# A change to a kernel

A Trainium2 kernel in Tile. Each change is traced through the code before it is run; then its result is given, and at the end why.

## The inputs

From the reference program:

~~~python
kernel_name = 'mk_conv_preact_d2_conv_nhwc96_29db72'
~~~

The reference program's inputs, by name, type and shape:

~~~text
x: float32 [1, 64, 64, 96]
L0_conv_in_proj_w: float32 [96, 384]
L0_conv_conv_w: float32 [192, 1, 3, 3]
L0_conv_conv_b: float32 [192]
L0_conv_x_proj_w: float32 [192, 38]
L0_conv_dt_proj_w: float32 [6, 192]
L0_conv_dt_proj_b: float32 [192]
L0_conv_A_log: float32 [192, 16]
L0_conv_D_skip: float32 [192]
L0_conv_out_proj_w: float32 [192, 96]
L0_conv_ln_g: float32 [192]
L0_conv_ln_b: float32 [192]
L1_conv_W_in: float32 [384, 96]
L1_conv_conv_w: float32 [192, 3]
L1_conv_conv_b: float32 [192]
L1_conv_W_x: float32 [38, 192]
L1_conv_W_dt: float32 [192, 6]
L1_conv_b_dt: float32 [192]
L1_conv_A_log: float32 [192, 16]
L1_conv_D: float32 [192]
L1_conv_W_out: float32 [96, 192]
~~~

## The kernel

This version passes the check below. Parts that the changes do not touch are left out, as marked.

~~~python
# ... lines 1 to 3 stand in the diff
import concourse.tile as tile
from concourse import mybir
from concourse._compat import with_exitstack
from concourse.masks import make_identity
F32 = mybir.dt.float32
BF16 = mybir.dt.bfloat16
AF = mybir.ActivationFunctionType
ALU = mybir.AluOpType
PSUM = bass.MemoryType.PSUM
DRAM = bass.MemoryType.DRAM
H = W = 64
L = H * W
C = 96
DI = 192
NS = 16
R = 6
E = R + 2 * NS
P = 128
HALF = DI - P
GRP = 3
NB = 512
NCH = L // NB
CH = 1024
NSC = L // CH
GN_EPS = 1e-5
LN_EPS = 1e-5
UNITS = ([(n,) for n in range(NS)], [(n, n + NS // 2) for n in range(NS // 2)])
A_COL = (0, NS)
# ... lines 32 to 39 stand in the diff
    cheb, poly = np.polynomial.chebyshev, np.polynomial.polynomial
    nodes = np.cos((np.arange(degree + 1) + 0.5) * np.pi / (degree + 1))
    at = (nodes + 1) / 2
    in_x = cheb.cheb2poly(cheb.chebfit(nodes, np.log1p(at) / at, degree))
    out = np.zeros(1)
    for a in in_x[::-1]:
        out = poly.polyadd(poly.polymul(out, [-1.0, 2.0]), [a])
    return [float(a) for a in out]
LOG1P = _log1p_coefficients()
WCLASS = ((0, 1, 160), (1, 2, 80), (2, 4, 56), (4, 16, 32))
DIRS = 4
WT = 192
WIN = WCLASS[0][2]
GONE = -105.0
def _log1p_quadratics(degree=8):
    cheb, poly = np.polynomial.chebyshev, np.polynomial.polynomial
    nodes = np.cos((np.arange(degree + 1) + 0.5) * np.pi / (degree + 1))
    at = (nodes + 1) / 2
    in_x = cheb.cheb2poly(cheb.chebfit(nodes, np.log1p(at) / at, degree))
# ... lines 59 to 65 left out
def free(ap, *dims, at=0):
    return bass.AP(ap.tensor, ap.offset + at, [list(ap.ap[0]), *(list(d) for d in dims)])
def window_classes(t):
    found, at = [], 0
    for lo, hi, steps in WCLASS:
        hi = min(hi, NS // (1 + t))
        found.append((lo, hi - lo, steps, at))
        at += (hi - lo) * DIRS * steps
    return found, at
def reverse(ap):
    part, (step, n) = ap.ap
    return bass.AP(ap.tensor, ap.offset + (n - 1) * step, [list(part), [-step, n]])
def group_norm_scale(nc, sb, ps, grp, stats, name):
    mv = sb.tile([C, 2], F32, name=f"mv_{name}")
    nc.vector.bn_aggr(mv, stats)
# ... lines 81 to 92 left out
def load_layer(nc, sb, vec, w_z, w_x, dt_w, w_out, name):
    lay = {}
    lay["vec"] = sb.tile([P, NVEC], F32, name=f"vec_{name}")
    nc.sync.dma_start(lay["vec"], vec)
    lay["A"] = sb.tile([P, NVEC - ALOG], F32, name=f"A_{name}")
    nc.scalar.activation(lay["A"], lay["vec"][:, ALOG:], AF.Exp)
    nc.vector.tensor_scalar(lay["A"], lay["A"], -1.0, None, ALU.mult)
    lay["w_z"] = sb.tile([C, 2, P], F32, name=f"wz_{name}")
    nc.scalar.dma_start(lay["w_z"], w_z)
    lay["dt_w"] = sb.tile([R, 2, P], F32, name=f"dtw_{name}")
    nc.scalar.dma_start(lay["dt_w"], dt_w)
    for key, src, n in (("w_x", w_x, E), ("w_out", w_out, C)):
        lay[key] = [
            sb.tile([P, n], F32, name=f"{key}0_{name}"),
            sb.tile([HALF, n], F32, name=f"{key}1_{name}"),
        ]
        nc.sync.dma_start(lay[key][0], src[0:P])
        nc.sync.dma_start(lay[key][1], src[P:DI])
    return lay
def load_layer1(nc, sb, vec, w_z, w_x, dt_w, w_out):
    lay = {}
    lay["vec"] = sb.tile([P, NG, 3], F32, name="vec_1")
    lay["A"] = sb.tile([P, NG, NJ], F32, name="A_1")
    raw = sb.tile([P, NG, E], F32, name="w_x_raw")
    lay["w_out"] = sb.tile([P, NG, C], F32, name="w_out_1")
    for hf in range(2):
        half = slice(hf * HALF, (hf + 1) * HALF)
        for to, src in ((raw, w_x), (lay["w_out"], w_out)):
            nc.sync.dma_start(to[half], src.rearrange("(g p) e -> p g e", g=NG))
        for g in range(NG):
            rows = slice(g * HALF, (g + 1) * HALF) if g < 2 else half
            nc.sync.dma_start(
                lay["vec"][half, g, :],
                vec[rows, 0:6].rearrange("p (q t) -> p q t", t=2)[:, :, g // 2],
            )
            first = ALOG + (NS if g == 2 else hf * NJ)
            nc.sync.dma_start(lay["A"][half, g, :], vec[rows, first : first + NJ])
    nc.scalar.activation(lay["A"], lay["A"], AF.Exp)
# ... lines 131 to 144 stand in the diff
    nc.tensor.matmul(out, w[1], rhs1, start=False, stop=True)
def conv_in(nc, lay, u, sb, ps, w_in, conv_w, taps, shifted, dbl, name):
    wi = sb.tile([C, 2 * P], F32, name=f"wi_{name}")
    nc.sync.dma_start(wi, w_in)
    cw = sb.tile([C, taps, 2 * P], F32, name=f"cw_{name}")
    nc.scalar.dma_start(
        cw.rearrange("p k d -> p (k d)"),
        conv_w.rearrange("o k d -> o (k d)").to_broadcast([C, taps * 2 * P]),
    )
    for k in range(taps):
        nc.vector.tensor_mul(cw[:, k, :], cw[:, k, :], wi)
    for c in range(NCH):
        col = bass.ts(c, NB)
        for t in range(2):
            pc = ps.tile([P, NB], F32, tag="conv", bufs=3, name=f"pc_{name}_{c}_{t}")
# ... lines 160 to 164 left out
            nc.scalar.activation(
                u[:, t, col], pc, AF.Silu, bias=lay["vec"][:, CB + t : CB + t + 1]
            )
        pd = ps.tile([E, NB], F32, tag="dbl", bufs=2, name=f"pd_{name}_{c}")
        over_inner(nc, pd, lay["w_x"], u[:, 0, col], u[0:HALF, 1, col])
        nc.vector.tensor_copy(dbl[:, col], pd)
def make_dt(nc, tc, lay, t, dt, dbl_dram, name):
    bias = lay["vec"][:, DTB + t : DTB + t + 1]
    with tc.tile_pool(name=f"dt_{name}", bufs=2) as sb, tc.tile_pool(
        name=f"dtp_{name}", bufs=2, space=PSUM
    ) as ps:
        for c in range(NCH):
            col = bass.ts(c, NB)
            low = sb.tile([R, NB], F32, tag="low", name=f"low_{name}_{c}")
            nc.sync.dma_start(low, dbl_dram[0:R, col])
            pv = ps.tile([P, NB], F32, tag="pv", name=f"pv_{name}_{c}")
            nc.tensor.matmul(pv, lay["dt_w"][:, t, :], low, start=True, stop=True)
            e = sb.tile([P, NB], F32, tag="e", name=f"e_{name}_{c}")
            nc.scalar.activation(e, pv, AF.Abs, bias=bias)
            nc.scalar.activation(e, e, AF.Exp, scale=-1.0)
            nc.vector.tensor_scalar(dt[:, col], pv, bias, 0.0, ALU.add, ALU.max)
# ... lines 186 to 189 left out
            nc.vector.tensor_add(dt[:, col], dt[:, col], p)
def load_states(nc, out, dbl_dram, first, states, c):
    share = P // len(states)
    for i, n in enumerate(states):
        row = dbl_dram[first + n : first + n + 1, bass.ts(c, CH)]
        nc.sync.dma_start(out[i * share : (i + 1) * share, :], row.to_broadcast([share, CH]))
def scan_tile(nc, lay, t, dt, w, gates, dbl_dram, fold, gate_bias, y, pools, name):
    units = UNITS[t]
    for ui, states in enumerate(units):
        a = lay["A"][:, A_COL[t] + ui : A_COL[t] + ui + 1]
        tag = f"{name}_{ui}"
        b, cc, da = [], [], []
        for c in range(NSC):
            b.append(pools["B"].tile([P, CH], F32, tag="B", name=f"B_{tag}_{c}"))
            load_states(nc, b[c], dbl_dram, R, states, c)
            cc.append(pools["C"].tile([P, CH], F32, tag="C", name=f"C_{tag}_{c}"))
            load_states(nc, cc[c], dbl_dram, R + NS, states, c)
            da.append(pools["dA"].tile([P, CH], F32, tag="dA", name=f"dA_{tag}_{c}"))
            nc.scalar.activation(da[c], dt[:, bass.ts(c, CH)], AF.Exp, scale=a)
        for gi, (backward, cum) in enumerate(gates):
            start = ui == 0 and gi == 0
            stop = ui == len(units) - 1 and gi == len(gates) - 1
            carry = 0.0
            for c in range(NSC)[:: -1 if backward else 1]:
                col = bass.ts(c, CH)
                if gi == 0:
                    nc.vector.tensor_mul(b[c], b[c], w[:, col])
                if cum is None:
                    f, into = b[c], b[c]
                else:
                    into = pools["g"].tile([P, CH], F32, tag="g", name=f"g_{tag}_{gi}_{c}")
                    nc.scalar.activation(into, cum[:, col], AF.Sigmoid, scale=a, bias=gate_bias)
                    nc.vector.tensor_mul(into, into, b[c])
                    f = into
                h = pools["h"].tile([P, CH], F32, tag="h", name=f"h_{tag}_{gi}_{c}")
                if backward:
                    nc.vector.tensor_tensor_scan(
                        reverse(h), reverse(da[c]), reverse(f), carry, ALU.mult, ALU.add
                    )
                    carry = h[:, 0:1]
                else:
                    nc.vector.tensor_tensor_scan(h, da[c], f, carry, ALU.mult, ALU.add)
                    carry = h[:, CH - 1 : CH]
                nc.vector.tensor_mul(into, h, cc[c])
                for k in range(CH // NB):
                    nc.tensor.matmul(
                        y[:, c * CH + k * NB : c * CH + (k + 1) * NB],
                        fold[t], into[:, bass.ts(k, NB)], start=start, stop=stop,
                    )
def layer0_front(nc, tc, out, keep, k, x, xT_dram, name):
# ... lines 240 to 242 left out
    with tc.tile_pool(name=f"front{name}", bufs=1) as sb, tc.tile_pool(
        name=f"frontp{name}", bufs=1, space=PSUM
    ) as ps:
        xt = sb.tile([P, L // P, C], F32, name=f"xt{name}")
        for q in range(4):
            n = L // P // 4
# ... lines 249 to 253 left out
        xT = sb.tile([C, L], F32, name=f"xT{name}")
        stats = sb.tile([C, NCH, nc.vector.BN_STATS_DIM], F32, name=f"stats0{name}")
# ... lines 256 to 258 left out
                nc.tensor.transpose(pt[:, bass.ts(j, P)], xt[:, c * (NB // P) + j, :], k["ident"])
# ... lines 260 to 263 left out
        rows = NB // W
# ... lines 265 to 284 left out
def softplus(nc, sb, dt, pv, bias, k, shape, name):
    e, acc, q = (sb.tile([P, *shape], F32, tag=f"sp{n}", name=f"sp{n}_{name}") for n in "eaq")
    nc.scalar.activation(e, pv, AF.Abs, bias=bias)
    nc.scalar.activation(e, e, AF.Exp, scale=-1.0)
    nc.scalar.activation(dt, pv, AF.Relu, bias=bias)
    of = e
    for i, (_, b) in enumerate(LOG1P_Q):
# ... lines 292 to 295 left out
        of = acc
    nc.vector.scalar_tensor_tensor(dt, acc, LOG1P_S, dt, ALU.mult, ALU.add)
def windows(nc, tc, k, lay, uw, keep, dram, flag):
# ... lines 299 to 301 left out
    rows_dram = dram.tile([2, 2, n_col], F32, name="rows_dram")
    with tc.tile_pool(name="win", bufs=1) as sb, tc.tile_pool(
        name="winp", bufs=1, space=PSUM
    ) as ps:
# ... lines 306 to 315 left out
        for part in range(2):
            for shift, (found, _) in ((0, classes[0]), (NS // 2, classes[1])):
                for first, n, steps, at in found:
                    row = R + part * NS + shift + first
# ... lines 320 to 326 left out
        for t in range(2):
            found, n_col = classes[t]
            flat = {}
            for part, key in enumerate("BC"):
                flat[key] = sb.tile([P, n_col], F32, name=f"w{key}_{t}")
                for i in range(1 + t):
                    share = P // (1 + t)
# ... lines 334 to 339 left out
            for h in range(2):
                two = slice(2 * h, 2 * h + 2)
                pv = ps.tile([P, 2, WIN], F32, tag="wp", bufs=2, name=f"pvw_{t}_{h}")
# ... lines 343 to 353 left out
            da, g = (sb.tile([P, n_col], F32, tag=f"w{n}", name=f"w{n}_{t}") for n in ("da", "g"))
            ends = sb.tile([P, NS // (1 + t), DIRS], F32, name=f"ends_{t}")
            for func in (AF.Exp, AF.Sigmoid):
                for first, n, steps, at in found:
                    for i in range(n):
# ... lines 359 to 365 left out
                        else:
                            nc.scalar.activation(
                                free(g, *dims, at=at_i), cum[:, :, 0:steps], func,
                                scale=a, bias=k["gate_bias"],
# ... lines 370 to 381 left out
            nc.vector.tensor_mul(g, g, flat["B"])
            h = flat["B"]
            nc.vector.tensor_tensor_scan(h, da, g, 0.0, ALU.mult, ALU.add)
            nc.vector.tensor_mul(g, h, flat["C"])
# ... lines 386 to 399 left out
            if t == 1:
                both = y
# ... lines 402 to 417 left out
        nc.tensor.transpose(pf, worst, k["ident"])
# ... lines 419 to 422 left out
def add_windows(nc, v, ys):
    for t, y in enumerate(ys):
        at = t * L
        for d in range(DIRS):
            if d < 2:
                dims = ((-1, WT),) if d else ((1, WT),)
                src = free(y, (1, WT), at=d * WT)
            else:
                s = -1 if d == 3 else 1
                dims = (s, WT // H), (s * W, H)
                src = free(y, (H, WT // H), (1, H), at=d * WT)
            to = free(v, *dims, at=at + (L - 1 if d % 2 else 0))
            nc.vector.tensor_add(to, to, src)
def layer0_short(nc, tc, k, lay, x, w_in, conv_w, v, xT_dram, dram, keep, flag):
    with tc.tile_pool(name="a", bufs=1) as sb, tc.tile_pool(name="ap", bufs=1, space=PSUM) as ps:
# ... lines 438 to 440 left out
        rows, side = NB // W, WT // H
        for t in range(2):
# ... lines 443 to 450 left out
            for d in (2, 3):
                s = -1 if d == 3 else 1
                at = 2 * H * side - 1 if d == 3 else 0
# ... lines 454 to 457 left out
        for c in (0, NCH - 1, *range(1, NCH - 1)):
            col = bass.ts(c, NB)
# ... lines 460 to 478 left out
def layer0_general(nc, tc, k, lay, x, w_in, conv_w, u, xT_dram, dram, keep):
    dbl_rows = dram.tile([E, L], F32, name="dbl_rows")
    dbl_cols = dram.tile([E, L], F32, name="dbl_cols")
    with tc.tile_pool(name="a", bufs=1) as sb, tc.tile_pool(name="ap", bufs=1, space=PSUM) as ps:
        pad, norm = layer0_front(nc, tc, sb, keep, k, x, xT_dram, "g")
        rows = NB // W
        dbl = sb.tile([E, L], F32, name="dbl0")
# ... lines 486 to 492 left out
        nc.vector.tensor_copy(
            dblc.rearrange("p (w h) -> p w h", h=H), dbl.rearrange("p (h w) -> p w h", w=W)
        )
        nc.scalar.dma_start(dbl_cols, dblc)
    for t in range(2):
        with tc.tile_pool(name=f"seq{t}", bufs=5) as seq:
            def seq_tile(name):
                return seq.tile([P, L], F32, tag="seq", name=f"{name}_{t}")
            def cumulate(dt, name):
                cf, cb = seq_tile(f"cf{name}"), seq_tile(f"cb{name}")
                one = k["ones"][:, 0:1].to_broadcast([P, L])
# ... lines 504 to 513 left out
            with ExitStack() as st:
                pools = {
                    k: st.enter_context(tc.tile_pool(name=f"{k}_{t}", bufs=n))
                    for k, n in (("B", 4), ("C", 4), ("dA", 4), ("g", 1), ("h", 2))
                }
                yp = st.enter_context(tc.tile_pool(name=f"y_{t}", bufs=1, space=PSUM))
                y = yp.tile([P, L], F32, tag="y", name=f"yr_{t}")
                scan_tile(nc, lay, t, dt, w, gates, dbl_rows, k["fold"], k["gate_bias"], y, pools, f"r{t}")
                dtc, wc = seq_tile("dtc"), seq_tile("wc")
                for to, of in ((dtc, dt), (wc, w)):
                    nc.scalar.copy(
                        to.rearrange("p (w h) -> p w h", h=H), of.rearrange("p (h w) -> p w h", w=W)
                    )
                for c in range(NCH):
                    col = bass.ts(c, NB)
                    nc.vector.scalar_tensor_tensor(
                        u[:, t, col], u[:, t, col], k["d4"][:, t : t + 1], y[:, col], ALU.mult, ALU.add
                    )
                gates = cumulate(dtc, "c")
                y = yp.tile([P, L], F32, tag="y", name=f"yc_{t}")
                scan_tile(nc, lay, t, dtc, wc, gates, dbl_cols, k["fold"], k["gate_bias"], y, pools, f"c{t}")
                for c in range(NCH):
                    nw = NB // H
                    view = u[:, t, :].rearrange("p (h w) -> p w h", w=W)[:, bass.ts(c, nw), :]
                    nc.vector.tensor_add(
                        view, view, y[:, bass.ts(c, NB)].rearrange("p (w h) -> p w h", h=H)
                    )
    return norm
def layer0_out(nc, tc, k, lay, u, mean0, rstd0, xT_dram, x1, stats):
    with tc.tile_pool(name="e", bufs=2) as sb, tc.tile_pool(name="ep", bufs=2, space=PSUM) as ps:
# ... lines 544 to 546 left out
        for c in range(NCH):
            col = bass.ts(c, NB)
            pm = ps.tile([P, NB], F32, tag="pm", name=f"pm_{c}")
            over_inner(nc, pm, mones, u[:, 0, col], u[0:HALF, 1, col])
            sq = sb.tile([P, 2, NB], F32, tag="sq", name=f"sq_{c}")
            for t in range(2):
                nc.vector.tensor_sub(u[:, t, col], u[:, t, col], pm)
                nc.scalar.activation(sq[:, t, :], u[:, t, col], AF.Square)
            pq = ps.tile([P, NB], F32, tag="pq", name=f"pq_{c}")
            over_inner(nc, pq, mones, sq[:, 0, :], sq[0:HALF, 1, :])
# ... lines 557 to 559 left out
            for t in range(2):
                nc.vector.scalar_tensor_tensor(
                    u[:, t, col], u[:, t, col], gsc[t], sd, ALU.mult, ALU.mult
                )
        for c in range(NCH):
            col = bass.ts(c, NB)
            xc = sb.tile([C, NB], F32, tag="xc", name=f"xc_{c}")
            nc.sync.dma_start(xc, xT_dram[:, col])
            xn = sb.tile([C, NB], F32, tag="xn", name=f"xn_{c}")
            nc.vector.tensor_scalar(xn, xc, mean0, rstd0, ALU.subtract, ALU.mult)
            for t in range(2):
                pz = ps.tile([P, NB], F32, tag="pz", name=f"pz0_{c}_{t}")
                nc.tensor.matmul(pz, lay["w_z"][:, t, :], xn, start=True, stop=True)
                sz = sb.tile([P, NB], F32, tag="sz", name=f"sz0_{c}_{t}")
                nc.scalar.activation(sz, pz, AF.Silu)
                nc.vector.scalar_tensor_tensor(
                    u[:, t, col], u[:, t, col], bsc[t], sz, ALU.add, ALU.mult
                )
            po = ps.tile([C, NB], F32, tag="po", name=f"po0_{c}")
            over_inner(nc, po, lay["w_out"], u[:, 0, col], u[0:HALF, 1, col])
            nc.vector.tensor_add(x1[:, col], po, xc)
            nc.vector.bn_stats(stats[:, c, :], x1[:, col])
class Ordered:
    def __init__(self, of, tc, last=None):
        self.of, self.tc, self.engine, self.last = of, tc, last is not None, last or {}
    def __getattr__(self, name):
        it = getattr(self.of, name)
        if not self.engine:
            if name not in self.last:
                self.last[name] = Ordered(it, self.tc, {"": None})
            return self.last[name]
        if not callable(it):
            return it
        def call(*args, **kw):
            ins = it(*args, **kw)
            if self.last[""] is not None:
                self.tc.add_manual_dep(
                    ins.ins, self.last[""], mybir.DependencyInfo(
                        mybir.DependencyClass.NoSync, mybir.DependencyReason.DATA
                    ),
                    reason="program order",
                )
# ... lines 602 to 616 stand in the diff
        self.cw = tap_weights(nc, fix, w_in, conv_w, 3, f"1{g}")
        with tc.tile_pool(name=f"gn1{g}", bufs=1, space=PSUM) as ps:
            self.mean, self.rstd = group_norm_scale(nc, fix, ps, k["grp"], stats, f"1{g}")
        self.shift = fix.tile([C, 1], F32, name=f"shift1{g}")
        nc.vector.scalar_tensor_tensor(
            self.shift, self.mean, -1.0, self.rstd, ALU.mult, ALU.mult
        )
        self.diag = fix.tile([P, NG, P], F32, name=f"diag{g}")
        for i in range(NG):
            nc.vector.tensor_scalar(
# ... lines 627 to 649 stand in the diff
        return slice(hf * NB, (hf + 1) * NB)
    def by_group(self, c, name, taps, evict):
        for g in range(NG):
            ps = self.misc([P, NB], f"{name}{g}", c)
            for j, (w, x) in enumerate(taps):
                for hf in range(2):
                    self.nc.tensor.matmul(
                        ps[self.half(hf), :], w[:, g * HALF : (g + 1) * HALF],
                        x[:, self.tokens(hf)], start=(j == 0), stop=(j == len(taps) - 1),
                    )
            evict(g, slice(g * NB, (g + 1) * NB), ps)
            yield
    def front_u(self, c, of):
        nc, lay = self.nc, self.lay
        of["xn"] = xn = self.tile("xn", [C, CH + 2], "xn", c)
        back = 2 if c else 0
        if not c:
            nc.gpsimd.memset(xn[:, 0:2], 0.0)
            for hf in range(2):
                nc.vector.tensor_scalar(
                    xn[:, 2 + hf * NB : 2 + (hf + 1) * NB], self.x1[:, self.tokens(hf)],
                    self.mean, self.rstd, ALU.subtract, ALU.mult,
                )
        else:
            nc.scalar.activation(
                xn[:, 2 - back :], self.x1[:, c * CH - back : (c + 1) * CH], AF.Identity,
                scale=self.rstd, bias=self.shift,
            )
        of["u"] = u = self.tile("u", [P, CW], "u", c)
        yield
        yield from self.by_group(
            c, "pc", [(self.cw[:, j, :], xn[:, j : j + CH]) for j in range(3)],
            lambda g, col, ps: nc.scalar.activation(
                u[:, col], ps, AF.Identity, bias=lay["vec"][:, g, 0:1]
            ),
        )
    def front_z(self, c, of):
        of["sz"] = sz = self.tile("sz", [P, CW], "sz", c)
        w_z = self.lay["w_z"].rearrange("c t p -> c (t p)")
        yield from self.by_group(
            c, "pz", [(w_z, of["xn"][:, 2 : 2 + CH])],
            lambda g, col, ps: self.nc.scalar.copy(sz[:, col], ps),
        )
    def silu(self, *tiles):
        for a in tiles:
            self.nc.scalar.activation(a, a, AF.Silu)
    def front_dbl(self, c, of):
        nc, lay, u = self.nc, self.lay, of["u"]
        of["dbl"] = dbl = self.tile("dbl", [ROWS, CH], "dbl", c)
        for hf in range(2):
            ps = self.misc([ROWS, NB], f"pd{hf}", c)
            for g in range(NG):
                nc.tensor.matmul(
                    ps, lay["w_x"][self.half(hf), g, :], u[self.half(hf), g * NB : (g + 1) * NB],
                    start=(g == 0), stop=(g == NG - 1),
# ... lines 705 to 711 stand in the diff
        of["e"], of["dt"] = self.tile("sp", [P, CW], "e", c), self.tile("dt", [P, CW], "dt", c)
        def v_parts(g, col, ps):
# ... lines 714 to 780 stand in the diff
        )
    def keep_last(self, s):
        i = s % UNIT
# ... lines 784 to 808 stand in the diff
            po = self.misc([P, NB // P, C], f"po{hf}", c)
            half = self.half(hf)
            for j in range(NB // P):
                at = c * CH + hf * NB + j * P
                terms = [
                    (v[half, g * NB + j * P : g * NB + (j + 1) * P], lay["w_out"][half, g, :])
                    for g in range(NG)
                ] + [(self.x1[:, at : at + P], k["ident"][0:C, 0:C])]
                for i, (lhsT, rhs) in enumerate(terms):
                    nc.tensor.matmul(po[:, j, :], lhsT, rhs, start=(i == 0), stop=(i == NG))
                if j == 1:
                    yield
            ob = self.tile("ob", [P, NB // P, C], "ob", f"{c}_{hf}")
            nc.scalar.copy(ob, po)
            nc.sync.dma_start(
                self.out[c * CH + hf * NB : c * CH + (hf + 1) * NB].rearrange(
                    "(k p) d -> p k d", p=P
                ),
# ... lines 827 to 899 stand in the diff
    w_in1, w_z1, cw1, w_x1, dt_w1, w_out1, vec1, out,
):
    nc = tc.nc
    const = ctx.enter_context(tc.tile_pool(name="const", bufs=1))
    dram = ctx.enter_context(tc.tile_pool(name="dram", bufs=1, space=DRAM))
    k = {}
    k["ident"] = ident = const.tile([P, P], F32, name="ident")
    make_identity(nc, ident)
    both = const.tile([P, P], F32, name="both")
    nc.vector.tensor_copy(both, ident)
    nc.vector.tensor_add(both[:, 0:HALF], both[:, 0:HALF], ident[:, HALF:P])
    nc.vector.tensor_copy(both[:, HALF:P], both[:, 0:HALF])
    k["fold"] = (ident, both)
    k["grp"] = grp = const.tile([C, C], F32, name="grp")
    nc.gpsimd.memset(grp, 1.0)
    for sign, base in ((1, 0), (-1, GRP - 1)):
        nc.gpsimd.affine_select(
            out=grp, in_=grp, compare_op=ALU.is_ge, fill=0.0, base=base,
            pattern=[[-GRP * sign, C // GRP], [0, GRP]], channel_multiplier=sign,
        )
    k["ones"] = const.tile([P, P], F32, name="ones")
    nc.gpsimd.memset(k["ones"], 1.0)
    mones = const.tile([P, P], F32, name="mones")
    nc.gpsimd.memset(mones, 1.0 / DI)
    k["mones"] = (mones, mones[0:HALF, :])
    k["gate_bias"] = const.tile([P, 1], F32, name="gate_bias")
    nc.gpsimd.memset(k["gate_bias"], -float(np.log(np.float64(np.float32(1e-12)))))
    k["ln_eps"] = const.tile([P, 1], F32, name="ln_eps")
    nc.gpsimd.memset(k["ln_eps"], LN_EPS)
# ... lines 929 to 941 stand in the diff
    lay0 = load_layer(nc, const, vec0, w_z0, w_x0, dt_w0, w_out0, "0")
    lay1 = load_layer1(nc, const, vec1, w_z1, w_x1, dt_w1, w_out1)
# ... lines 944 to 950 stand in the diff
        g = "g" if general else ""
        with tc.tile_pool(name=f"one{g}", bufs=1) as one:
            x1 = one.tile([C, L], F32, name=f"x1{g}")
            stats = one.tile([C, NCH, nc.vector.BN_STATS_DIM], F32, name=f"stats1{g}")
            with tc.tile_pool(name=f"res{g}", bufs=1) as res:
                u = res.tile([P, 2, L], F32, name=f"u{g}")
                if general:
                    norm = layer0_general(
                        nc, tc, k, lay0, x, w_in0, cw0, u, xT_dram, dram, res
                    )
                else:
                    norm = layer0_short(
                        nc, tc, k, lay0, x, w_in0, cw0, u, xT_dram, dram, res, flag
# ... lines 964 to 970 stand in the diff
        run(True)
def _tiles(a):
    return np.concatenate([a[..., :P], a[..., P:], a[..., P:]], axis=-1)
def _vectors(conv_b, dt_b, d, g, b, a_log):
    columns = [_tiles(v).reshape(2, P).T for v in (conv_b, dt_b, d, g, b)]
    low, high = a_log[P:, : NS // 2], a_log[P:, NS // 2 :]
    return np.concatenate([*columns, a_log[:P], np.concatenate([low, high])], axis=1)
def kernel(**inputs):
    import concourse.bacc as _bacc
    from concourse.bass_utils import run_bass_kernel_spmd as _run
    i = {k: np.asarray(v) for k, v in inputs.items()}
    l0 = {k[len("L0_conv_") :]: v for k, v in i.items() if k.startswith("L0_conv_")}
    l1 = {k[len("L1_conv_") :]: v for k, v in i.items() if k.startswith("L1_conv_")}
    w_in1 = l1["W_in"].T
    none = l1["D"]
    arrays = {
        "x": i["x"].reshape(L, C),
        "w_in0": _tiles(l0["in_proj_w"][:, :DI]),
        "w_z0": _tiles(l0["in_proj_w"][:, DI:]).reshape(C, 2, P),
        "cw0": _tiles(l0["conv_w"].reshape(DI, 9).T)[None],
        "w_x0": l0["x_proj_w"],
        "dt_w0": _tiles(l0["dt_proj_w"]).reshape(R, 2, P),
# ... lines 993 to 996 left out
        "w_in1": _tiles(w_in1[:, :DI]),
        "w_z1": _tiles(w_in1[:, DI:]).reshape(C, 2, P),
        "cw1": _tiles(l1["conv_w"].T)[None],
        "w_x1": l1["W_x"].T,
        "dt_w1": _tiles(l1["W_dt"].T).reshape(R, 2, P),
# ... lines 1002 to 1006 left out
    args = [
        nc.dram_tensor(f"in_{k}", v.shape, mybir.dt.from_np(v.dtype), kind="ExternalInput").ap()
        for k, v in arrays.items()
    ]
    args.append(nc.dram_tensor("out_0", (L, C), F32, kind="ExternalOutput").ap())
# ... lines 1012 to 1014 left out
    return r.results[0]["out_0"].reshape(i["x"].shape)
~~~

## The check

Each version is built for the chip and then run in the instruction-level simulator with its race detector on. The run must end, and the outputs must be finite and agree with the reference within bounds. A version can fail by a data race, a semaphore race, a deadlock, NaN or inf, wrong values, a read of memory that it has not written, or a refusal by the build. The simulator fills memory that was never written with NaN and refuses most reads of bytes that still belong to an earlier tile. Tile gives a tile its slot at its first write; tiles of one tag take their slots in the order in which the code first writes them, while other ready work may be reordered; a deadlock over slots is found when the kernel is built. The race detector takes semaphore waits and drains, with what follows from them, as order. Queue order serves between TensorE's matmuls and transposes, except in the row-tile case below; on another engine it does not order a compute instruction's write after an earlier compute instruction's read, whatever the distance. It also counts as data races, when nothing orders them, two engines on one PSUM bank and 32-partition quadrant, reads included; two matmuls from different row tiles of one tiling mode into one bank and quadrant; and two Pool instructions in which different Q7 cores both read or both write the same 16 partitions, the cores being counted from each operand's start partition. A wait on an engine's compute instruction covers its earlier compute instructions. Most reads of SBUF or PSUM bytes last written under another tensor's name are refused, padding included.

## Change 1, to the kernel above

~~~diff
--- before.py
+++ after.py
@@ -1,3 +1,4 @@
+import itertools
 from contextlib import ExitStack
 import numpy as np
 import concourse.bass as bass
@@ -32,8 +33,8 @@
 NG, NJ = 3, NS // 2
 UNIT = NJ * NG
 CW = NG * NB
-B_ROWS, DT_ROW, C_ROW = 96, 96, 96 + R
-ROWS = C_ROW + NS
+BC_ROW = 32
+ROWS = BC_ROW + 2 * NS
 CB, DTB, DSK, LNG, LNB, ALOG = 0, 2, 4, 6, 8, 10
 NVEC = ALOG + NS + NS // 2
 def _log1p_coefficients(degree=9):
@@ -131,14 +132,12 @@
     nc.vector.tensor_scalar(lay["A"], lay["A"], -1.0, None, ALU.mult)
     lay["w_z"] = sb.tile([C, 2, P], F32, name="wz_1")
     nc.scalar.dma_start(lay["w_z"], w_z)
-    lay["dt_w"] = sb.tile([DT_ROW + R, 2, P], F32, name="dtw_1")
-    nc.scalar.dma_start(lay["dt_w"][DT_ROW:], dt_w)
+    lay["dt_w"] = sb.tile([R, 2, P], F32, name="dtw_1")
+    nc.scalar.dma_start(lay["dt_w"], dt_w)
     lay["w_x"] = wx = sb.tile([P, NG, ROWS], F32, name="w_x_1")
     nc.gpsimd.memset(wx, 0.0)
-    for copy in range(3):
-        nc.gpsimd.tensor_copy(wx[:, :, 32 * copy : 32 * copy + NS], raw[:, :, R : R + NS])
-    nc.gpsimd.tensor_copy(wx[:, :, DT_ROW : DT_ROW + R], raw[:, :, 0:R])
-    nc.gpsimd.tensor_copy(wx[:, :, C_ROW : C_ROW + NS], raw[:, :, R + NS : E])
+    nc.gpsimd.tensor_copy(wx[:, :, 0:R], raw[:, :, 0:R])
+    nc.gpsimd.tensor_copy(wx[:, :, BC_ROW:ROWS], raw[:, :, R:E])
     return lay
 def over_inner(nc, out, w, rhs0, rhs1):
     nc.tensor.matmul(out, w[0], rhs0, start=True, stop=False)
@@ -602,15 +601,17 @@
             self.last[""] = ins.ins.name
             return ins
         return call
+def together(*steps):
+    for _ in itertools.zip_longest(*steps):
+        yield
 class Layer1:
-    def __init__(self, nc, tc, st, k, lay, w_in, conv_w, x1, stats, c_dram, out, g):
-        self.k, self.lay, self.x1, self.c_dram, self.out, self.g = k, lay, x1, c_dram, out, g
+    def __init__(self, nc, tc, st, k, lay, w_in, conv_w, x1, stats, rows_dram, out, g):
+        self.k, self.lay, self.x1, self.rows_dram, self.out, self.g = k, lay, x1, rows_dram, out, g
         self.pools = {
             n: st.enter_context(tc.tile_pool(name=f"{n}_1{g}", bufs=b))
             for n, b in (
-                ("fix", 1), ("xn", 1), ("u", 2), ("sz", 2), ("sp", 1), ("dt", 1), ("dup", 2),
-                ("dbl", 1), ("parts", 2), ("split", 1), ("C", 3), ("dA", 3), ("h", 3), ("p", 3),
-                ("ob", 2),
+                ("fix", 1), ("xn", 1), ("u", 2), ("sz", 2), ("sp", 1), ("dt", 1), ("dts", 4),
+                ("ws", 3), ("dbl", 1), ("B", 1), ("C", 6), ("dA", 4), ("h", 3), ("ob", 2),
             )
         }
         fix = self.pools["fix"]
@@ -627,23 +628,15 @@
                 self.diag[:, i, :], k["ident"], lay["vec"][:, i, 2:3], None, ALU.mult
             )
         self.last = fix.tile([P, UNIT], F32, name=f"last{g}")
-        for n, width in (("B", CH), ("f", CH), ("misc", NB), *((f"y{i}", NB) for i in range(NG))):
+        for n, bufs in (("w", 1), ("f", 1), ("y", 2), ("misc", 2)):
             self.pools[n] = st.enter_context(
-                tc.tile_pool(name=f"{n}_1{g}", bufs=1, space=PSUM)
+                tc.tile_pool(name=f"{n}_1{g}", bufs=bufs, space=PSUM)
             )
         self.nc = Ordered(nc, tc)
-        self.warm = 0
     def tile(self, pool, shape, name, at, dtype=F32):
         return self.pools[pool].tile(shape, dtype, tag=name, name=f"{name}{self.g}_{at}")
     def misc(self, shape, name, at):
-        pool, full = "misc", shape
-        if self.warm is not None:
-            pool = ("misc", "f", "B")[self.warm % 3]
-            self.warm += 1
-            if pool != "misc":
-                full = [shape[0], CH // NB, *shape[1:]]
-        tile = self.pools[pool].tile(full, F32, tag=pool, name=f"{name}{self.g}_{at}")
-        return tile if pool == "misc" else tile[:, 0]
+        return self.pools["misc"].tile(shape, F32, tag="misc", name=f"{name}{self.g}_{at}")
     def half(self, hf):
         return slice(hf * HALF, (hf + 1) * HALF)
     def tokens(self, hf):
@@ -705,7 +698,7 @@
                 )
             nc.scalar.copy(dbl[:, self.tokens(hf)], ps)
             if hf:
-                nc.sync.dma_start(self.c_dram[:, bass.ts(c, CH)], dbl[C_ROW : C_ROW + NS, :])
+                nc.sync.dma_start(self.rows_dram[:, bass.ts(c, CH)], dbl[BC_ROW:ROWS, :])
             yield
     def front_v(self, c, of):
         nc, lay, dbl = self.nc, self.lay, of["dbl"]
@@ -714,67 +707,63 @@
             bias = lay["vec"][:, g, 1:2]
             nc.scalar.activation(of["e"][:, col], ps, AF.Abs, bias=bias)
             nc.scalar.activation(of["dt"][:, col], ps, AF.Relu, bias=bias)
-        rows = slice(DT_ROW, DT_ROW + R)
         yield from self.by_group(
-            c, "pv", [(lay["dt_w"][rows].rearrange("r t p -> r (t p)"), dbl[rows, :])], v_parts
+            c, "pv", [(lay["dt_w"].rearrange("r t p -> r (t p)"), dbl[0:R, :])], v_parts
         )
-    def front_dt(self, c, of):
-        nc, e, dt = self.nc, of["e"], of["dt"]
+    def front_dt(self, c, of, groups):
+        nc, n = self.nc, len(groups)
+        at = f"{c}_{groups[0]}"
+        col = slice(groups[0] * NB, (groups[-1] + 1) * NB)
+        e, dt = of["e"][:, col], of["dt"][:, col]
         nc.scalar.activation(e, e, AF.Exp, scale=-1.0)
-        acc, last = self.tile("sp", [P, CW], "acc", c), e
+        acc, last = self.tile("sp", [P, n * NB], "acc", at), e
         for i, (_, b) in enumerate(LOG1P_Q):
-            q = self.tile("sp", [P, CW], "q", f"{c}_{i}")
+            q = self.tile("sp", [P, n * NB], "q", f"{at}_{i}")
             nc.scalar.activation(q, e, AF.Square, bias=self.k["quad"][:, i : i + 1])
             nc.vector.scalar_tensor_tensor(acc, q, b, last, ALU.add, ALU.mult)
             last = acc
             yield
         nc.vector.scalar_tensor_tensor(dt, acc, LOG1P_S, dt, ALU.mult, ALU.add)
-        w = self.tile("dt", [P, CW], "w", c)
-        (nc.gpsimd if c else nc.vector).tensor_mul(w, dt, of["u"])
-        for key, src in (("dts", dt), ("ws", w)):
-            of[key] = both = self.tile("dup", [P, NG, CH], key, c)
-            for share in range(2):
-                for hf in range(2):
-                    nc.sync.dma_start(
-                        both[self.half(share), :, self.tokens(hf)],
-                        src[self.half(hf), :].rearrange("p (g s) -> p g s", g=NG),
-                    )
+        w = acc
+        (nc.gpsimd if c else nc.vector).tensor_mul(w, dt, of["u"][:, col])
+        for i, g in enumerate(groups):
+            for key, src in (("dts", dt), ("ws", w)):
+                of[key, g] = both = self.tile(key, [P, CH], key, f"{c}_{g}")
+                for share in range(2):
+                    for hf in range(2):
+                        queue = nc.sync if c or share else nc.scalar
+                        queue.dma_start(
+                            both[self.half(share), self.tokens(hf)],
+                            src[self.half(hf), i * NB : (i + 1) * NB],
+                        )
         yield
-    def front_b(self, c, of):
-        nc, dbl = self.nc, of["dbl"]
-        of["B"] = parts = self.tile("parts", [B_ROWS, CH], "parts", c, BF16)
-        rest = self.pools["sp"].tile([B_ROWS, CH], F32, tag="q", name=f"rest{self.g}_{c}")
-        mid = self.tile("split", [B_ROWS, CH], "mid", c, BF16)
-        nc.scalar.copy(parts, dbl[0:B_ROWS, :])
-        nc.gpsimd.tensor_sub(rest, dbl[0:B_ROWS, :], parts)
-        yield
-        nc.scalar.copy(parts[32:64, :], rest[32:64, :])
-        nc.scalar.copy(mid[64:96, :], rest[64:96, :])
-        nc.gpsimd.tensor_sub(parts[64:96, :], rest[64:96, :], mid[64:96, :])
-        yield
-    def load(self, pair):
-        c, j = divmod(pair, NJ)
-        self.C[pair] = self.tile("C", [P, CH], "C", pair)
-        load_states(self.nc, self.C[pair], self.c_dram, 0, (j, j + NJ), c)
-    def spread(self, pair):
-        c, j = divmod(pair, NJ)
-        self.B[pair] = b = self.tile("B", [P, CH], "B", pair)
-        for hf in range(2):
-            self.nc.tensor.matmul(
-                b[:, self.tokens(hf)], self.k["pick"][:, j, :],
-                self.chunks[c]["B"][:, self.tokens(hf)], start=True, stop=True,
-            )
+    def load(self, out, row, c, j):
+        self.nc.sync.dma_start(
+            out.rearrange("(s p) n -> s p n", s=2),
+            self.rows_dram[row + j : row + j + NJ + 1 : NJ, bass.ts(c, CH)]
+            .rearrange("s (o n) -> s o n", o=1).to_broadcast([2, HALF, CH]),
+        )
+    def load_b(self, c, j):
+        self.B[c, j] = self.pools["B"].tile([P, CH], F32, tag=f"B{j}", name=f"B{self.g}_{c}_{j}")
+        self.load(self.B[c, j], 0, c, j)
+    def load_c(self, s):
+        c, i = divmod(s, UNIT)
+        self.units[s]["C"] = self.tile("C", [P, CH], "C", s)
+        self.load(self.units[s]["C"], NS, c, i % NJ)
+    def keep_w(self, c, g):
+        self.w = self.tile("w", [P, CH], "w", f"{c}_{g}")
+        self.nc.scalar.copy(self.w, self.chunks[c]["ws", g])
     def decay(self, s):
-        (c, i), g = divmod(s, UNIT), s % NG
+        c, i = divmod(s, UNIT)
+        g, j = divmod(i, NJ)
         self.units[s]["dA"] = da = self.tile("dA", [P, CH], "dA", s)
         self.nc.scalar.activation(
-            da, self.chunks[c]["dts"][:, g, :], AF.Exp,
-            scale=self.lay["A"][:, g, i // NG : i // NG + 1],
+            da, self.chunks[c]["dts", g], AF.Exp, scale=self.lay["A"][:, g, j : j + 1]
         )
     def scan(self, s):
-        of, (c, i), g = self.units[s], divmod(s, UNIT), s % NG
+        of, (c, i) = self.units[s], divmod(s, UNIT)
         f = self.tile("f", [P, CH], "f", s)
-        self.nc.vector.tensor_mul(f, self.B[s // NG], self.chunks[c]["ws"][:, g, :])
+        self.nc.vector.tensor_mul(f, self.w, self.B[c, i % NJ])
         of["h"] = self.tile("h", [P, CH], "h", s)
         self.nc.vector.tensor_tensor_scan(
             of["h"], of["dA"], f, self.last[:, i : i + 1] if c else 0.0, ALU.mult, ALU.add
@@ -784,25 +773,24 @@
         self.nc.scalar.copy(self.last[:, i : i + 1], self.units[s]["h"][:, CH - 1 : CH])
     def times_c(self, s):
         of = self.units[s]
-        of["p"] = self.tile("p", [P, CH], "p", s)
-        self.nc.gpsimd.tensor_mul(of["p"], self.C[s // NG], of["h"])
+        self.nc.gpsimd.tensor_mul(of["C"], of["C"], of["h"])
     def fold(self, s):
-        nc, k, of, (c, i), g = self.nc, self.k, self.units[s], divmod(s, UNIT), s % NG
-        chunk = self.chunks[c]
-        if i < NG:
-            chunk[f"y{g}"] = self.tile(f"y{g}", [P, NB], f"y{g}", c)
+        nc, of, (c, i) = self.nc, self.units[s], divmod(s, UNIT)
+        chunk, (g, j) = self.chunks[c], divmod(i, NJ)
+        if j == 0:
+            chunk["y", g] = self.tile("y", [P, NB], "y", f"{c}_{g}")
             nc.tensor.matmul(
-                chunk[f"y{g}"], self.diag[:, g, :], chunk["u"][:, g * NB : (g + 1) * NB],
+                chunk["y", g], self.diag[:, g, :], chunk["u"][:, g * NB : (g + 1) * NB],
                 start=True, stop=False,
             )
         for hf in range(2):
             nc.tensor.matmul(
-                chunk[f"y{g}"][self.half(hf), :], k["fold"][1][:, 0:HALF],
-                of["p"][:, self.tokens(hf)], start=False, stop=(i >= UNIT - NG),
+                chunk["y", g][self.half(hf), :], self.k["fold"][1][:, 0:HALF],
+                of["C"][:, self.tokens(hf)], start=False, stop=(j == NJ - 1),
             )
     def gate(self, c, g):
         of, col = self.chunks[c], slice(g * NB, (g + 1) * NB)
-        self.nc.vector.tensor_mul(of["sz"][:, col], of[f"y{g}"], of["sz"][:, col])
+        self.nc.vector.tensor_mul(of["sz"][:, col], of["y", g], of["sz"][:, col])
     def back(self, c):
         nc, k, lay, v = self.nc, self.k, self.lay, self.chunks[c]["sz"]
         for hf in range(2):
@@ -827,73 +815,82 @@
                 ob,
             )
             yield
-    def between(self, c):
-        more = c + 1 < NSC
-        if more:
-            after, this = self.chunks[c + 1], self.chunks[c]
-            yield from self.front_u(c + 1, after)
-        else:
-            for _ in range(NG + 1):
-                yield
-        if c:
-            yield from self.back(c - 1)
-        if more:
-            yield from self.front_z(c + 1, after)
-            self.silu(after["u"], after["sz"], *(() if c else (this["sz"],)))
-            yield from self.front_dbl(c + 1, after)
-            b = self.front_b(c + 1, after)
-            for _ in self.front_v(c + 1, after):
-                next(b, None)
-                yield
-            yield from self.front_dt(c + 1, after)
+    def ahead(self, c):
+        this = self.chunks[c]
+        work = [self.front_dt(0, this, (1, 2))] if c == 0 else []
+        if c + 1 < NSC:
+            after = self.chunks[c + 1]
+            work.append(self.front_u(c + 1, after))
+        yield from together(*work)
+        if c + 1 == NSC:
+            return
+        work = [self.front_z(0, this)] if c == 0 else []
+        yield from together(*work, self.front_z(c + 1, after))
+        self.silu(after["u"], after["sz"], *(() if c else (this["sz"],)))
+        yield
+        yield from self.front_dbl(c + 1, after)
+        yield from self.front_v(c + 1, after)
+        yield from self.front_dt(c + 1, after, (0, 1, 2))
     def run(self):
         n = NSC * UNIT
         self.chunks = [{} for _ in range(NSC)]
         self.units = [{} for _ in range(n)]
-        self.C, self.B = {}, {}
+        self.B = {}
         of = self.chunks[0]
         for _ in self.front_u(0, of):
             pass
         self.silu(of["u"])
-        for step in (self.front_dbl, self.front_v, self.front_b, self.front_dt, self.front_z):
-            for _ in step(0, of):
+        for step in (self.front_dbl(0, of), self.front_v(0, of), self.front_dt(0, of, (0,))):
+            for _ in step:
                 pass
-        self.warm = None
-        self.load(0)
-        self.load(1)
-        self.decay(0)
-        self.decay(1)
-        self.spread(0)
-        for s in range(n + NG):
-            (c, i), g = divmod(s, UNIT), s % NG
+        self.load_b(0, 0)
+        for s in range(3):
+            self.load_c(s)
+            self.load_b(0, s + 1)
+        self.keep_w(0, 0)
+        for s in range(3):
+            self.decay(s)
+        ahead = behind = iter(())
+        for s in range(n + 4):
+            c, i = divmod(s, UNIT)
+            g, j = divmod(i, NJ)
             if i == 0 and c < NSC:
-                work = self.between(c)
-            if g == 0 and s // NG + 2 < n // NG:
-                self.load(s // NG + 2)
+                ahead = self.ahead(c)
+            if s < n:
+                if s + 3 < n:
+                    self.load_c(s + 3)
+                if i < NJ and i + 4 < NJ and c == 0:
+                    self.load_b(0, i + 4)
+                if g == NG - 1 and j and c + 1 < NSC:
+                    self.load_b(c + 1, j - 1)
+                if i == 0 and c:
+                    self.load_b(c, NJ - 1)
             if 0 < s <= n - UNIT:
                 self.keep_last(s - 1)
-            if s + 2 < n:
-                self.decay(s + 2)
+            if s + 3 < n:
+                self.decay(s + 3)
             if s < n:
                 self.scan(s)
+                if j == NJ - 1 and s + 1 < n:
+                    self.keep_w(*divmod((s + 1) // NJ, NG))
             if 1 <= s <= n:
                 self.times_c(s - 1)
             if 2 <= s <= n + 1:
                 self.fold(s - 2)
-            if g == NG - 1 and s + 1 < n:
-                self.spread(s // NG + 1)
-            if s >= UNIT and i < NG:
-                self.gate(c - 1, g)
-            if c < NSC:
-                next(work, None)
-                if i == UNIT - 1:
-                    for _ in work:
-                        pass
-        for _ in self.back(NSC - 1):
+            if s >= NJ and j == 3:
+                self.gate(*divmod(s // NJ - 1, NG))
+                if g == 0:
+                    behind = self.back(c - 1)
+            next(ahead, None)
+            next(behind, None)
+            if i == UNIT - 1:
+                for _ in ahead:
+                    pass
+        for _ in behind:
             pass
-def layer1(nc, tc, k, lay, w_in, conv_w, x1, stats, c_dram, out, g):
+def layer1(nc, tc, k, lay, w_in, conv_w, x1, stats, rows_dram, out, g):
     with ExitStack() as st:
-        Layer1(nc, tc, st, k, lay, w_in, conv_w, x1, stats, c_dram, out, g).run()
+        Layer1(nc, tc, st, k, lay, w_in, conv_w, x1, stats, rows_dram, out, g).run()
 @with_exitstack
 def tile_kernel(
     ctx: ExitStack, tc: tile.TileContext, x, w_in0, w_z0, cw0, w_x0, dt_w0, w_out0, vec0,
@@ -929,13 +926,6 @@
     k["quad"] = const.tile([P, len(LOG1P_Q)], F32, name="quad")
     for i, (a, _) in enumerate(LOG1P_Q):
         nc.gpsimd.memset(k["quad"][:, i : i + 1], a)
-    k["pick"] = pick = const.tile([B_ROWS, NJ, P], BF16, name="pick")
-    for r in range(0, B_ROWS, 32):
-        for hf in range(2):
-            nc.gpsimd.tensor_copy(
-                pick[r : r + 32, :, hf * HALF : (hf + 1) * HALF],
-                free(ident[r : r + 32, :], (1, NJ), (0, HALF), at=r + hf * NJ),
-            )
     k["within"] = const.tile([P, DIRS, WIN], F32, name="within")
     nc.gpsimd.memset(k["within"], 1.0)
     nc.gpsimd.memset(k["within"][:, :, 0:1], 0.0)
@@ -944,7 +934,7 @@
     k["d4"] = const.tile([P, 2], F32, name="d4")
     nc.vector.tensor_scalar(k["d4"], lay0["vec"][:, DSK : DSK + 2], 4.0, None, ALU.mult)
     xT_dram = dram.tile([C, L], F32, name="xT_dram")
-    c_dram = dram.tile([NS, L], F32, name="c_dram")
+    rows_dram = dram.tile([2 * NS, L], F32, name="bc_dram")
     flag = const.tile([1, 1], mybir.dt.int32, name="flag")
     flag_dram = dram.tile([1, 1], mybir.dt.int32, name="flag_dram")
     def run(general):
@@ -964,7 +954,7 @@
                     )
                     nc.sync.dma_start(flag_dram, flag)
                 layer0_out(nc, tc, k, lay0, u, *norm, xT_dram, x1, stats)
-            layer1(nc, tc, k, lay1, w_in1, cw1, x1, stats, c_dram, out, g)
+            layer1(nc, tc, k, lay1, w_in1, cw1, x1, stats, rows_dram, out, g)
     run(False)
     open_gates = nc.values_load(flag_dram, min_val=0, max_val=1)
     with tc.If(open_gates > 0):
~~~

### Trace

1. The diff, in order.
 - Imports: `itertools`.
 - Constants: `BC_ROW = 32`, `ROWS = BC_ROW + 2 * NS` = 64. `B_ROWS`, `DT_ROW` and `C_ROW` go.
 - `load_layer1`: `dt_w` becomes [6, 2, 128]. `w_x_1` becomes [128, 3, 64] and is filled by two Pool copies.
 - `together` is new. The `Layer1` pools change: `dts` 4, `ws` 3, `B` 1, `C` 6, `dA` 4. `dup`, `parts`, `split` and `p` go; `xn` stays 1.
 - PSUM pools become `w` 1, `f` 1, `y` 2, `misc` 2. `warm` goes.
 - `front_dbl` stores 32 rows. `front_v` reads `dbl[0:R]`. `front_dt` works on groups. `front_b` and `spread` go; `load` is rewritten, and `load_b`, `load_c` and `keep_w` come.
 - `decay`, `scan`, `times_c`, `fold` and `gate` use group-major unit numbers.
 - `ahead` replaces `between`, and `run` is rewritten.
 - `pick` goes, and the DRAM rows become [32, L].

2. Layer weights. `raw` has E = 38 columns. `wx[:, :, 0:R]` takes 0:6 and `wx[:, :, 32:64]` takes 6:38, so 32 columns meet 32. The memset covers columns 6 to 31. The `front_dbl` output has 64 partitions, `dbl[0:R]` and `dt_w` both start at partition 0, and `dbl[32:64]` matches the 32 rows of `rows_dram`. All these bytes are written before use.

3. PSUM sum. `w` is [P, 1024] F32 = 4096 B = 2 banks, and `f` is 2. `y` is 2 × 1 and `misc` is 2 × 1. The total is 8 of 8 banks. The `back` tile is 4 × 96 × 4 = 1536 B, inside one bank. In `scan`, `tensor_mul(f, self.w, B)` has one PSUM input, the SBUF `B` being the other. The Trainium skill's PSUM page allows VectorE at most one tensor input from PSUM, so this operand set is legal. ScalarE writes `w` as F32, a 4-byte dtype, also legal.

4. SBUF sum in bytes per partition, single tiles rounded up to 32.
 - `xn` 4128, `u` 12288, `sz` 12288: 28704.
 - `sp` 3 × 6144 = 18432: 47136. `dt` 6144: 53280.
 - `dts` 16384: 69664. `ws` 12288: 81952. `dbl` 4096: 86048.
 - `B`, eight tags of 4096: 118816. `C` 24576: 143392. `dA` 16384: 159776.
 - `h` 12288: 172064. `ob` 3072: 175136. `x1` 16384 and `stats` 192: 191712.
 - Printed constants come to about 13152 and `fix` to about 6048 if the unprinted `tap_weights` keeps a [C, 3, 256] tile and a [C, 256] tile. Total about 210912.
 The SBUF page gives about 208 KiB = 212992 usable. It fits by about 2 KB on these terms. Lines left out could add small tiles, so this stays a minor doubt.

5. Prelude of `run`. The steps issued for chunk 0 are `front_u(0)`, `silu(of["u"])`, `front_dbl(0)`, `front_v(0)` and `front_dt(0, (0,))`. The old tuple ended in `self.front_z`; the new one does not. `front_u(0)` has written `xn` at 0, and the conv matmuls have read it. Question: who still needs `xn` at 0? `front_z` reads `of["xn"][:, 2 : 2 + CH]`, so chunk 0's z projection is still owed.

6. Trip s = 0. `ahead = self.ahead(0)`. Its first list is `[self.front_dt(0, this, (1, 2))]` followed by `front_u(1, after)`, run under `yield from together(*work)`. The first `next(ahead, None)` advances both. `front_u(1)` executes `self.tile("xn", [P-side C, CH + 2], "xn", 1)` in effect, then `nc.scalar.activation(xn[:, 2 - back :], self.x1[...], ...)`, the first write of the chunk 1 tile. Later advances issue its `pc` matmuls, which read the chunk 1 tile. `zip_longest` returns only when both generators are exhausted.

7. Only then does `work = [self.front_z(0, this)] if c == 0 else []` run. Its matmuls read the chunk 0 `xn`. Question: does the pool hold two `xn` tiles? The list says `("fix", 1), ("xn", 1)`, both tiles have tag `xn`, and there is one slot. The chunk 1 write needs that slot, whose release depends on every accessor of the chunk 0 tile, including the `pz0` matmuls of `front_z(0)`.

8. Can those later matmuls be moved ahead to free the slot? `self.nc = Ordered(nc, tc)` adds a `NoSync` edge from each instruction to the previous one of the same engine, with reason "program order". On TensorE, the `pz` matmuls of chunk 0 follow the `pc` matmuls of chunk 1. The latter read what the ScalarE activation writes into the chunk 1 `xn`. The cycle is: activation on `xn` 1 waits for the release of `xn` 0; the release waits for `pz` of chunk 0; `pz` waits in order for `pc` of chunk 1; `pc` waits for the activation. Nothing in it depends on timing.

9. Does the same pattern close for c ≥ 1? There, `front_z(c + 1)` runs after `front_u(c + 1)` and before `front_u(c + 2)`, so each `xn` is finished before the next is written. Only the chunk 0 to 1 handover is affected. In the old order `front_z(0)` lay in the prelude, before `between(0)`, so one slot was enough.

10. `dts` and `ws` timing. Groups 1 and 2 of chunk 0 are issued on the fifth advance if `LOG1P_Q` has four entries (its builder is left out), at s = 4. `decay(8)` comes at s = 5 and `keep_w(0, 1)` at s = 7, so both find their keys. Chunk 1 needs 5 + 3 + 1 + 2 + 3 = 14 advances, then its DMAs on the 19th at s = 18; `decay(24)` is at s = 21. `dts` tile 1_2 reuses the slot of 0_1, last read by `decay(15)` at s = 12. `ws` 1_2 reuses 0_2, read by `keep_w` at s = 15. These close.

11. `B` slots. At g = 2, `load_b(c + 1, j - 1)` follows the scan of the same j at s - 1, and `load_b(c, 7)` at i = 0 follows the scan at s - 1. For chunk 0, `B` 4 to 7 are loaded at s = 0 to 3. `C` has 6 slots against loads three ahead and folds two behind. `y` has 2 slots: `gate` at j = 3 reads group g - 1 before group g + 1 starts at the next j = 0 fold. `w` is rewritten by `keep_w` only after the scan at j = 7. All close.

12. Weighing. The SBUF total is close but fits on the printed terms, and the PSUM total is exact. The `xn` cycle of steps 6 to 8 is certain on every schedule, because the engine order is pinned and the pool has one slot. It is met while slots are assigned, before any value is computed. The forecast is a deadlock over the `xn` slot, found when the kernel is built.

Verdict before the run: it deadlocks (chance of passing: 3 in 100).

### Result

The version deadlocked.

~~~text
DeadlockException: Deadlock detected!
Tile xn_1_1273 (needed by I-1274, InstActivation from kernel.py::593) is waiting for a slot of tag 'xn' of pool 'xn_1' (bufs=1); all of that tag's slots are held by xn_0_1151.
Tile C_6_1326 (needed by I-1327, InstDMACopy from kernel.py::593) is waiting for a slot of tag 'C' of pool 'C_1' (bufs=6); all of that tag's slots are held by C_0_1238, C_1_1242, C_2_1246, C_3_1258, C_4_1276, C_5_1299.
If the tiles on a line above must be live at the same time, raise bufs= for their tag or give some of them another tag.
  line 1002, in kernel: with tile.TileContext(nc) as tc:
~~~

## Trying a fix

Steps 7 and 8 found it: `xn_1_1273` waits for the slot of `xn_0_1151`; the `C_6` line follows, its folds queued behind. `front_z(0)` must precede `front_u(1)`. The same slip hits `sz`: chunk 2's copy precedes the `back(0)` matmuls that free it, so `front_u(c + 1)` starts three advances later.

~~~diff
--- before.py
+++ after.py
@@ -821,10 +821,10 @@
         if c + 1 < NSC:
             after = self.chunks[c + 1]
-            work.append(self.front_u(c + 1, after))
+            first = range(NG) if c else self.front_z(0, this)
+            work.append(itertools.chain(first, self.front_u(c + 1, after)))
         yield from together(*work)
         if c + 1 == NSC:
             return
-        work = [self.front_z(0, this)] if c == 0 else []
-        yield from together(*work, self.front_z(c + 1, after))
+        yield from self.front_z(c + 1, after)
         self.silu(after["u"], after["sz"], *(() if c else (this["sz"],)))
         yield
~~~

Seven advances now precede `front_z(c + 1)`, so `sz` is rewritten at trip offset 7, after `back` ends at 6. Chunk 0's silu falls at s = 10, before `gate` at 11. With four quadratics, likely from degree 8, the `dts` DMAs fall at offset 20, one trip before `decay` needs them. No pool grows. Left are the close SBUF total and the partition-split DMA view in `load`. Chance of passing: 82 in 100.

The patched version was refused by the build.

~~~text
ValueError: I-1237: the build refuses the DMA traced at kernel.py:593. Dim 1 of its destination access pattern on B_0_0_1236, [[65536, 2], [1024, 64], [1, 1024]] ([step, count] in elements), steps 1 partition, but only dim 0's step may select partitions of SB. Step partitions in dim 0 only: reorder the other side of the copy instead, or issue one DMA for each step of dim 1.
  line 1004, in kernel: r = _run(nc, [{f"in_{k}": v for k, v in arrays.items()}], core_ids=[0])
~~~

### A second try, on top of the first

The first fault is gone: slots were assigned and the build went on to the DMAs, where another fault that it hid now shows. The message refuses I-1237, whose destination on `B_0_0_1236` is [[65536, 2], [1024, 64], [1, 1024]]. That is `out.rearrange("(s p) n -> s p n", s=2)` in the new `load`: one partition's row is 1024 elements, so dim 0 steps 64 partitions and dim 1 steps one. Only dim 0 may select partitions. `load_b` and `load_c` both pass through `load`, so every B and C load has it. The repair can give each half of the partitions its own DMA. `load_states`, which the kernel used before, does so: shares of 64 partitions read rows `row + j` and `row + j + NJ`, each broadcast. The printed `dts` and `ws` DMAs already step partitions in dim 0 only.

~~~diff
--- before.py
+++ after.py
@@ -739,9 +739,5 @@
         yield
     def load(self, out, row, c, j):
-        self.nc.sync.dma_start(
-            out.rearrange("(s p) n -> s p n", s=2),
-            self.rows_dram[row + j : row + j + NJ + 1 : NJ, bass.ts(c, CH)]
-            .rearrange("s (o n) -> s o n", o=1).to_broadcast([2, HALF, CH]),
-        )
+        load_states(self.nc, out, self.rows_dram, row, (j, j + NJ), c)
     def load_b(self, c, j):
         self.B[c, j] = self.pools["B"].tile([P, CH], F32, tag=f"B{j}", name=f"B{self.g}_{c}_{j}")
~~~

Each load becomes two DMAs to partitions 0 to 63 and 64 to 127, the form in which the kernel loaded C before the change, with the same rows and bytes. Tiles, slots and order stay as they were, so the closed slot cycles remain closed. The new cost is twice the DMAs for B and C on the sync queue. The remaining risk is a race or a value fault that only the simulator run, not yet reached, would show. Chance of passing: 88 in 100.

The patched version passed the check.

The run confirms that both refusals are gone, not the `sz` hunk, which no run tested alone; the patched version was not run on a chip. The patch cures both faults. It gives up the start of `front_u` beside `front_dt(0, this, (1, 2))`, three advances later in each chunk that has a successor, and the single DMA per load. The four quadratics were a guess at the left-out `LOG1P_Q` builder.

## Why change 1 failed

A slot frees only after every accessor of the tile it holds, and `Ordered` pins each engine to the code's order, so a last reader issued behind the new tile's users on the same engine can never come first. The passing kernel had `self.front_z` in the prelude tuple and ran `back(c - 1)` before `front_z(c + 1)`, which protected one `xn` and two `sz` slots.

The refusal over `load` has its own rule. On an SBUF operand only dim 0 of the access pattern selects partitions. The Trainium skill's page on DMA says that such a view builds and mis-addresses on the chip; here the build refuses it. The old `load` went through `load_states`, whose destination is a plain partition slice for each share.

On a chip. The build stops while the instructions are being ordered, so no program exists and nothing reaches a chip.

The trace in hindsight. Steps 6 to 8 decided it. The trace did not foresee the `C` line; its C count in step 11 recounts correctly and fails only because the fold matmuls are stuck. Step 2 matched row counts without looking at the destination view in `load`, and step 11 left out the two `sz` slots: for chunk 2, `front_z` started at trip offset 4, while `back(0)` ended only at offset 6. Step 4 rested on left-out lines for `tap_weights`; the patched version leaves these pools unchanged and passes, so the space suffices. Step 10 assumed four entries in `LOG1P_Q`. The pass bears out at most four: with five, the `dts` tile of group 0 in chunk 1 would be made at s = 21, after `decay(24)` had looked for it.

To carry over. When a change defers a reader of a tile in a pool with few slots, check that it is still issued before the write that needs its slot, above all where manual dependencies pin each engine to program order. Check every new SBUF view of a DMA too: only dim 0 may step partitions.
